# A change to a kernel

A Trainium2 kernel in raw Bass. Each change is traced through the code before it is run; then its result is given, and at the end why.

## The inputs

From the reference program:

~~~python
kernel_name = 'mk_conv_preact_d4_conv_nchw96_45f794'
~~~

The reference program's inputs, by name, type and shape:

~~~text
x: float32 [2, 96, 48, 48]
L0_conv_in_proj_w: float32 [384, 96]
L0_conv_conv_w: float32 [192, 1, 3, 3]
L0_conv_conv_b: float32 [192]
L0_conv_x_proj_w: float32 [4, 38, 192]
L0_conv_dt_proj_w: float32 [4, 192, 6]
L0_conv_dt_proj_b: float32 [4, 192]
L0_conv_A_log: float32 [4, 192, 16]
L0_conv_Ds: float32 [4, 192]
L0_conv_ln_g: float32 [192]
L0_conv_ln_b: float32 [192]
L0_conv_c1_w: float32 [384, 192, 1, 1]
L0_conv_c1_b: float32 [384]
L0_conv_bn1_g: float32 [384]
L0_conv_bn1_b: float32 [384]
L0_conv_bn1_m: float32 [384]
L0_conv_bn1_v: float32 [384]
L0_conv_c2_w: float32 [384, 1, 3, 3]
L0_conv_c2_b: float32 [384]
L0_conv_bn2_g: float32 [384]
L0_conv_bn2_b: float32 [384]
L0_conv_bn2_m: float32 [384]
L0_conv_bn2_v: float32 [384]
L0_conv_c3_w: float32 [96, 384, 1, 1]
L0_conv_c3_b: float32 [96]
L0_conv_se1_w: float32 [48, 96]
L0_conv_se1_b: float32 [48]
L0_conv_se2_w: float32 [96, 48]
L0_conv_se2_b: float32 [96]
L1_conv_weight: float32 [96, 96, 96]
L1_conv_bias: float32 [96]
L1_conv_mask: float32 [96, 96, 96]
L2_conv_diff_metric: float32 [96, 2, 2]
L3_conv_conv0_w: float32 [32, 32, 3, 3]
L3_conv_conv0_b: float32 [32]
L3_conv_conv05_w: float32 [64, 64, 1, 1]
L3_conv_conv05_b: float32 [64]
L3_conv_conv1_w: float32 [64, 64, 1, 1]
L3_conv_conv1_b: float32 [64]
L3_conv_conv2_w: float32 [96, 96, 3, 3]
L3_conv_conv2_b: float32 [96]
L3_conv_alpha_w1: float32 [8, 32]
L3_conv_alpha_b1: float32 [8]
L3_conv_alpha_w2: float32 [1, 8]
L3_conv_alpha_b2: float32 [1]
L3_conv_gfreq_w1: float32 [8, 32]
L3_conv_gfreq_b1: float32 [8]
L3_conv_gfreq_w2: float32 [128, 8]
L3_conv_gfreq_b2: float32 [128]
L3_conv_gsp_w1: float32 [8, 32]
L3_conv_gsp_b1: float32 [8]
L3_conv_gsp_w2: float32 [64, 8]
L3_conv_gsp_b2: float32 [64]
L3_conv_gfft_w1: float32 [8, 32]
L3_conv_gfft_b1: float32 [8]
L3_conv_gfft_w2: float32 [128, 8]
L3_conv_gfft_b2: float32 [128]
~~~

## The kernel

This version passes the check below. Parts that the changes do not touch are left out, as marked.

~~~python
from contextlib import ExitStack
import math
import numpy as np
import concourse.bass as bass
from concourse import mybir
F32 = mybir.dt.float32
BF16 = mybir.dt.bfloat16
I32 = mybir.dt.int32
ALU = mybir.AluOpType
ACT = mybir.ActivationFunctionType
AX = mybir.AxisListType
B, C, H, W = 2, 96, 48, 48
L = H * W
E = 2 * C
T = B * E // 128
R, N = 6, 16
K = 4
CH = 8 * W
NC = L // CH
BANK = 512
SEG = 2 * CH
NSEG = L // SEG
PW = W + 2
LOG_FLOOR = math.log(1e12)
PAIR_ROWS = (C // 2) * C + C // 2
# ... lines 26 to 29 left out
UH = W // 2 + 1
class Steps:
    def __init__(self, eng, sem):
        self.eng, self.sem, self.n = eng, sem, 0
# ... lines 34 to 39 left out
    def sb(name, shape, dt=F32):
        return ctx.enter_context(nc.sbuf_tensor(f"{tag}_{name}", shape, dt))
    def sem(name):
        s = ctx.enter_context(nc.semaphore(f"{tag}_{name}"))
        numbers.append(s.num)
        return s
# ... lines 46 to 63 left out
def banks(ps, first, count):
    return ps[:, first * BANK:(first + count) * BANK].rearrange("p (c n) -> p c n", n=BANK)[:, :, 0:CH]
# ... lines 66 to 69 left out
def group_norm(nc, tag, X, ps, gavg, st, outs, eps=1e-5):
    with ExitStack() as ctx:
        sb, sem = space(nc, ctx, tag)
        bn = sb("bn", [C, B, NC, 6])
        d, sq, var, t1, t2 = (sb(n, [C, B]) for n in ("d", "sq", "var", "t1", "t2"))
        s_dve, s_stat, s_mean, s_spread, s_var, s_inv, s_root = map(
            sem, ("dve", "stat", "mean", "spread", "var", "inv", "root"))
# ... lines 77 to 116 left out
        _, sem = space(nc, ctx, tag)
        s_in = sem("in")
# ... lines 119 to 124 left out
def l0_project(nc, a, XG, ps, XI, Z, ahead):
    with ExitStack() as ctx:
        sb, sem = space(nc, ctx, "l0p")
        w_in = sb("w_in", [C, 2 * E])
        cw = sb("cw", [128, T, TAPS])
        cb = sb("cb", [128, T])
# ... lines 131 to 133 left out
        s_in, s_pad, s_mm, s_ev, s_silu, s_tap, s_first, s_prod, s_sum = map(
            sem, "in pad mm ev silu tap first prod sum".split())
# ... lines 136 to 141 left out
        def _(sp):
            sp.dma_start(w_in[:, :], a["w_in"]).then_inc(s_in, 16)
            sp.dma_start(cw[:, :, :], a["cw"]).then_inc(s_in, 16)
            sp.dma_start(cb[:, :], a["cb"]).then_inc(s_in, 16)
# ... lines 146 to 150 left out
        def _(pe):
            pe.wait_ge(s_in, 48)
            for j in range(2 * T):
                half, t = divmod(j, T)
                for c in range(NC):
# ... lines 156 to 158 left out
                    for lo, hi, w0, b in parts[t]:
                        mm = pe.matmul(ps[lo:hi, (q % 8) * BANK:(q % 8) * BANK + CH],
                                       w_in[:, half * E + w0:half * E + w0 + hi - lo],
                                       XG[:, b, c * CH:(c + 1) * CH], start=True, stop=True)
                    mm.then_inc(s_mm, 1)
        @block.scalar
        def _(act):
            act.wait_ge(s_pad, T)
            act.wait_ge(s_in, 48)
            for j in range(2 * T):
                half, t = divmod(j, T)
                for c in range(NC):
# ... lines 171 to 173 left out
                    if half:
                        act.copy(Z[:, t, c * CH:(c + 1) * CH], src).then_inc(s_ev, 1)
                    else:
                        act.copy(pad[:, t, 1 + 8 * c:9 + 8 * c, 1:1 + W],
                                 src.rearrange("p (h w) -> p h w", w=W)).then_inc(s_ev, 1)
                if not half:
                    act.wait_ge(s_ev, NC * (j + 1))
                    for i in range(SUMS[t] + 1):
                        dy, dx = divmod(i, 3)
# ... lines 183 to 186 left out
                        act.activation(by_image(dst), pad[:, t, dy:dy + H, dx:dx + W], ACT.Copy,
                                       scale=cw[:, t, i:i + 1]).then_inc(s_prod if i else s_first, 1)
            for t in range(T):
                act.wait_ge(s_tap, sum(own[:t + 1]))
                act.activation(XI[:, t, :], acc[:, t, :], ACT.Silu, bias=cb[:, t:t + 1]).then_inc(s_silu, 1)
            act.wait_ge(s_silu, T)
        @block.vector
        def _(dve):
# ... lines 195 to 197 left out
            for t in range(T):
# ... lines 199 to 202 left out
                for n, i in enumerate(range(SUMS[t] + 1, TAPS)):
                    dy, dx = divmod(i, 3)
# ... lines 205 to 219 left out
def l0_rows(nc, a, ps, XI, P, d, w_bc, w_dt, al):
    with ExitStack() as ctx:
        sb, sem = space(nc, ctx, "l0r")
        na = sb("na", [128, K * T, 2 * N])
        bc = sb("bc", [128, 2, L])
        rest = sb("rest", [128, L])
        parts = sb("parts", [128, 2, 3, L], BF16)
        wa, wb, mask = (sb(n, [128, PT, C]) for n in ("wa", "wb", "mask"))
        s_wa, s_wb, s_ma, s_mb, s_pair, s_wout = map(sem, "wa wb ma mb pair wout".split())
        s_bc, s_bce, s_hi, s_mid, s_lo, s_rest, s_na, s_out = map(
            sem, "bc bce hi mid lo rest na out".split())
        block = ctx.enter_context(nc.Block())
        @block.sync
        def _(sp):
            for dst, src, s_done in ((wa, "wa", s_wa), (mask, "ma", s_ma), (wb, "wb", s_wb)):
                sp.dma_start(dst[:, :, :], a[src]).then_inc(s_done, 16)
            sp.wait_ge(s_na, 2)
            sp.dma_start(d["na"].rearrange("g p n -> p g n"), na[:, :, :]).then_inc(s_out, 16)
# ... lines 238 to 243 stand in the diff
                        k, s = 2 * m + r // 2, r % 2
                        sp.dma_start(d["bc"][k, s, i * B * N:(i + 1) * B * N, :],
# ... lines 246 to 252 stand in the diff
            pool.wait_ge(s_wa, 16)
            pool.wait_ge(s_ma, 16)
            pool.tensor_tensor(wa[:, :, :], wa[:, :, :], mask[:, :, :], ALU.mult).then_inc(s_pair, 1)
            pool.wait_ge(s_wb, 16)
            pool.wait_ge(s_mb, 16)
            pool.tensor_tensor(wb[:, :, :], wb[:, :, :], mask[:, :, :], ALU.mult).then_inc(s_pair, 1)
            pool.wait_ge(s_pair, 2)
            pool.tensor_tensor(wa[:, 1:, :], wa[:, 1:, :], wb[:, 1:, :], ALU.add).then_inc(s_pair, 1)
            pool.wait_ge(s_pair, 3)
            pool.tensor_tensor(wa[C:128, 0, :], wa[C:128, 0, :], wb[C:128, 0, :], ALU.add).then_inc(s_pair, 1)
        @block.tensor
        def _(pe):
            for q in range(3 * NC):
                m, c = divmod(q, NC)
                if q >= 8:
                    pe.wait_ge(s_bce, q - 7)
                o = (q % 8) * BANK
                for t in range(T):
                    w = w_bc[:, m, t, :] if m < 2 else w_dt[:, t, :]
                    mm = pe.matmul(ps[0:128 if m < 2 else K * B * R, o:o + CH], w, XI[:, t, c * CH:(c + 1) * CH],
                                   start=(t == 0), stop=(t == T - 1))
                mm.then_inc(s_bc, 1)
        @block.scalar
        def _(act):
            act.mul(na[:, :, 0:N], al[:, :, :], -1.0).then_inc(s_na, 1)
            act.mul(na[:, :, N:2 * N], al[:, :, :], -0.5).then_inc(s_na, 1)
            for m in range(2):
                for c in range(NC):
                    q = m * NC + c
                    act.wait_ge(s_bc, q + 1)
                    for r in range(2):
                        ins = act.copy(scan_order(bc[:, m, :], 2 * m + r)[64 * r:64 * r + 64, 8 * c:8 * c + 8, :],
                                       ps[64 * r:64 * r + 64, (q % 8) * BANK:(q % 8) * BANK + CH]
                                       .rearrange("p (h w) -> p h w", w=W))
                    ins.then_inc(s_bce, 1)
                act.wait_ge(s_bce, NC * (m + 1))
                act.copy(parts[:, m, 0, :], bc[:, m, :]).then_inc(s_hi, 1)
                act.wait_ge(s_rest, m + 1)
                act.copy(parts[:, m, 1, :], rest[:, :]).then_inc(s_mid, 1)
            for c in range(NC):
                q = 2 * NC + c
                act.wait_ge(s_bc, q + 1)
                act.copy(P[:, c * CH:(c + 1) * CH], ps[0:K * B * R, (q % 8) * BANK:(q % 8) * BANK + CH]
                         ).then_inc(s_bce, 1)
        @block.vector
        def _(dve):
            for m in range(2):
# ... lines 300 to 302 left out
                dve.tensor_tensor(rest[:, :], bc[:, m, :], parts[:, m, 0, :], ALU.subtract).then_inc(s_rest, 1)
# ... lines 304 to 306 left out
def l0_steps(nc, ps, XI, P, d, w_up, dtb):
    with ExitStack() as ctx:
        sb, sem = space(nc, ctx, "l0s")
        NS = 4
        HI = L // 2
        x0, e, ln, wm = (sb(n, [128, NS, HI]) for n in ("x0", "e", "ln", "wm"))
        dl, vv = (sb(n, [128, 2, L]) for n in ("dl", "vv"))
        s_up, s_x0, s_ab, s_e, s_ln, s_wm, s_c, s_sumv, s_sump, s_min, s_dl, s_vv = map(
            sem, "up x0 ab e ln wm c sumv sump min dl vv".split())
        s_store = [sem(f"store{i}") for i in range(2)]
# ... lines 317 to 320 left out
        def rows(tile, q):
# ... lines 322 to 324 left out
        def _(sp):
            for g in range(G):
                sp.wait_ge(s_dl, 2 * g + 2)
                sp.dma_start(d["dlt"][g], dl[:, g % 2, :]).then_inc(s_store[g % 2], 16)
# ... lines 329 to 333 left out
        def _(pe):
            for q in range(Q):
# ... lines 336 to 338 left out
                for c in range(3 * half, 3 * half + 3):
                    mm = pe.matmul(ps[:, c * BANK:c * BANK + CH], w_up[:, g, :],
                                   P[:, c * CH:(c + 1) * CH], start=True, stop=True)
                mm.then_inc(s_up, 1)
        @block.scalar
        def _(act):
            act.preload_act_table_set("natural_log_exp_and_others")
            for i in range(Q + 1):
                q = i
                if q < Q:
                    g, half, s = q // 2, q % 2, q % NS
                    b = dtb[:, g // K, g % K:g % K + 1]
# ... lines 351 to 353 left out
                    act.activation(x0[:, s, :].rearrange("p (c n) -> p c n", n=CH), banks(ps, 3 * half, 3),
                                   ACT.Identity, bias=b).then_inc(s_x0, 1)
                    act.activation(e[:, s, :].rearrange("p (c n) -> p c n", n=CH), banks(ps, 3 * half, 3),
                                   ACT.Abs, bias=b).then_inc(s_ab, 1)
                q = i - 1
                if 0 <= q < Q:
                    act.wait_ge(s_ab, q + 1)
                    act.activation(e[:, q % NS, :], e[:, q % NS, :], ACT.Exp, scale=-1.0).then_inc(s_e, 1)
                    act.wait_ge(s_e, q + 1)
                    act.activation(ln[:, q % NS, :], e[:, q % NS, :], ACT.Ln, bias=1.0).then_inc(s_ln, 1)
        @block.vector
        def _(dve):
            n_own = 0
            for i in range(Q + 2):
# ... lines 368 to 372 left out
                if 0 <= q < Q:
                    s = q % NS
                    if by_dve(q):
                        dve.wait_ge(s_c, q + 1)
# ... lines 377 to 384 left out
                if q >= 0:
                    dve.wait_ge(s_dl, q + 1)
                    half = q % 2
                    dve.tensor_tensor(rows(vv, q), by_image(XI[:, q // 2 // K, half * HI:(half + 1) * HI]),
                                      rows(dl, q), ALU.mult).then_inc(s_vv, 1)
                q = i - 1
                if 0 <= q < Q:
# ... lines 392 to 395 left out
                    dve.scalar_tensor_tensor(rows(dl, q), by_image(x0[:, s, :]), 0.0, by_image(ln[:, s, :]),
                                             ALU.max, ALU.add).then_inc(s_dl, 1)
        @block.gpsimd
        def _(pool):
            for q in range(Q):
                s = q % NS
                pool.wait_ge(s_wm, q + 1)
                pool.tensor_tensor(wm[:, s, :], e[:, s, :], wm[:, s, :], ALU.subtract).then_inc(s_c, 1)
                if not by_dve(q):
                    pool.wait_ge(s_c, q + 1)
                    pool.wait_ge(s_ln, q + 1)
                    pool.tensor_tensor(ln[:, s, :], ln[:, s, :], wm[:, s, :], ALU.add).then_inc(s_sump, 1)
# ... lines 408 to 636 stand in the diff
        yk = sb("yk", [128, 3, L])
        Ds = sb("Ds", [128, T, K])
        dsum = sb("dsum", [128, T])
        gb = sb("gb", [128, T, 2])
        avg = sb("avg", [128, 7, 128])
        sq = sb("sq", [128, T, L])
        iv = sb("iv", [128, T, L])
        avgv, selv = sb("avgv", [128, T, B]), sb("selv", [B, T, 128])
        var, root = sb("var", [B, L]), sb("root", [B, L])
        s_in, s_dve, s_mean, s_yc, s_sq, s_var, s_eps, s_inv, s_root, s_rep, s_n, s_aff, s_add = map(
            sem, "in dve mean yc sq var eps inv root rep n aff add".split())
        s_ds, s_ahead = sem("ds"), sem("ahead")
        s_y = [sem(f"y{t}") for t in range(T)]
        s_k = [sem(f"k{i}") for i in range(3)]
        mix = [[(0, 0), (1, 1)], [(0, 2), (1, 3), (2, 4)], [(1, 5), (2, 6)]]
        adds = [(t, k) for t in range(T) for k in range(1, K)]
        block = ctx.enter_context(nc.Block())
        @block.sync
        def _(sp):
            sp.dma_start(Ds[:, :, :], a["Ds"]).then_inc(s_ds, 16)
            for j, (t, k) in enumerate(adds):
                if k == 1:
                    sp.dma_start(Y[:, t, :], d["y"][t * K]).then_inc(s_y[t], 16)
# ... lines 660 to 668 left out
                sp.dma_start(yk[:, j % 3, :], d["y"][t * K + k]).then_inc(s_k[j % 3], 16)
            sp.wait_ge(s_ahead, 16 * len(ahead))
        @block.tensor
        def _(pe):
            pe.wait_ge(s_in, 64)
            for q in range(T * NC):
                t, c = divmod(q, NC)
                if not c:
                    pe.wait_ge(s_add, min(t + 2, T) * (K - 1))
# ... lines 678 to 680 left out
                for m, (f, blk) in enumerate(mix[t]):
                    mm = pe.matmul(ps[:, o:o + CH], avg[:, blk, :], Y[:, f, c * CH:(c + 1) * CH],
                                   start=(m == 0), stop=(m == len(mix[t]) - 1))
                mm.then_inc(s_mean, 1)
            pe.wait_ge(s_sq, T)
            for c in range(NC):
                for t in range(T):
                    mm = pe.matmul(ps[0:B, c * BANK:c * BANK + CH], avgv[:, t, :], sq[:, t, c * CH:(c + 1) * CH],
                                   start=(t == 0), stop=(t == T - 1))
                mm.then_inc(s_var, 1)
            pe.wait_ge(s_eps, NC)
            for q in range(NC * T):
                c, t = divmod(q, T)
# ... lines 694 to 699 left out
        def _(act):
# ... lines 701 to 707 left out
            for q in range(NC * T):
# ... lines 709 to 711 left out
                act.activation(ch, ch, ACT.Identity, scale=gb[:, t, 0:1], bias=gb[:, t, 1:2]).then_inc(s_aff, 1)
        @block.vector
        def _(dve):
# ... lines 715 to 717 left out
            for j, (t, k) in enumerate(adds):
                dve.wait_ge(s_k[j % 3], 16 * (j // 3 + 1))
                if k == 1:
                    dve.wait_ge(s_y[t], 16)
# ... lines 722 to 730 left out
            for q in range(T * NC):
# ... lines 732 to 734 left out
                cs = slice(c * CH, (c + 1) * CH)
                dve.tensor_tensor(iv[:, t, cs], Y[:, t, cs], ps[:, o:o + CH], ALU.subtract).then_inc(s_yc, 1)
            for c in range(NC):
                cs = slice(c * CH, (c + 1) * CH)
                dve.wait_ge(s_var, c + 1)
                dve.tensor_scalar(var[:, cs], ps[0:B, c * BANK:c * BANK + CH], 1e-5, None, ALU.add).then_inc(s_eps, 1)
            for c in range(NC):
                cs = slice(c * CH, (c + 1) * CH)
                dve.wait_ge(s_eps, c + 1)
                dve.reciprocal(root[:, cs], var[:, cs]).then_inc(s_inv, 1)
            def normalise(c):
                for t in range(T):
                    q = c * T + t
                    dve.wait_ge(s_rep, q + 1)
                    cs = slice(c * CH, (c + 1) * CH)
                    dve.tensor_tensor(yk[:, t, cs], ps[:, (q % 8) * BANK:(q % 8) * BANK + CH], iv[:, t, cs], ALU.mult
                                      ).then_inc(s_n, 1)
            for c in range(NC + 1):
                if c < NC:
                    normalise(c)
                if c:
                    cs = slice((c - 1) * CH, c * CH)
# ... lines 757 to 759 left out
def l0_ffn(nc, ps, X, U, acc, w):
# ... lines 761 to 765 left out
    with ExitStack() as ctx:
        sb, sem = space(nc, ctx, "l0f")
# ... lines 768 to 777 left out
        (s_dve, s_inv, s_root, s_bn, s_pad, s_c1, s_ev, s_tap, s_t3, s_c3, s_o, s_m, s_h, s_s1, s_g, s_e
         ) = map(sem, "dve inv root bn pad c1 ev tap t3 c3 o m h s1 g e".split())
        s_first, s_prod, s_sum = map(sem, "first prod sum".split())
# ... lines 781 to 784 left out
        def _(pe):
            def c1_tile(j):
                b, ot = tiles[j]
                for c in range(NC):
                    if j:
                        pe.wait_ge(s_ev, NC * (j - 1) + c + 1)
                    for f, (lo, hi, t) in enumerate(feeds[b]):
                        mm = pe.matmul(ps[:, c * BANK:c * BANK + CH], c1[lo:hi, t, ot * 128:(ot + 1) * 128],
                                       U[lo:hi, t, c * CH:(c + 1) * CH], start=(f == 0), stop=(f == 1))
                    mm.then_inc(s_c1, 1)
            def c3_first():
                pe.wait_ge(s_t3, OT)
                for c in range(NC):
# ... lines 798 to 800 left out
                    for ot in range(OT):
                        mm = pe.matmul(ps[0:C, o:o + CH], c3[:, ot, :], t3[:, ot, c * CH:(c + 1) * CH],
                                       start=(ot == 0), stop=(ot == OT - 1))
                    mm.then_inc(s_c3, 1)
            def c3_second():
                pe.wait_ge(s_ev, 2 * OT * NC)
                for ot in range(OT):
                    pe.wait_ge(s_t3, OT + ot + 1)
                    for c in range(NC):
                        mm = pe.matmul(ps[0:C, c * BANK:c * BANK + CH], c3[:, ot, :], t3[:, ot, c * CH:(c + 1) * CH],
# ... lines 811 to 824 left out
        def _(act):
# ... lines 826 to 829 left out
            def stage(j):
# ... lines 831 to 833 left out
                for c in range(NC):
                    act.wait_ge(s_c1, NC * j + c + 1)
                    act.activation(pad[:, j % 3, 1 + 8 * c:9 + 8 * c, 1:1 + W],
                                   ps[:, c * BANK:c * BANK + CH].rearrange("p (h w) -> p h w", w=W), ACT.Relu,
                                   scale=sc[:, 0, ot:ot + 1], bias=bi[:, 0, ot:ot + 1]).then_inc(s_ev, 1)
                act.wait_ge(s_ev, NC * (j + 1))
                for i in range(SUMS[j] + 1):
# ... lines 841 to 845 left out
                    act.activation(by_image(dst), pad[:, j % 3, dy:dy + H, dx:dx + W], ACT.Copy,
                                   scale=c2[:, ot, i:i + 1]).then_inc(s_prod if i else s_first, 1)
            def finish(j):
# ... lines 849 to 852 left out
                act.activation(t3[:, ot, :], acc[:, j % 3, :], ACT.Relu, scale=sc[:, 1, ot:ot + 1],
                               bias=bi[:, 1, ot:ot + 1]).then_inc(s_t3, 1)
# ... lines 855 to 923 left out
        sb, sem = space(nc, ctx, "l1")
        wa = sb("wa", [128, PT, C])
        bias = sb("bias", [C, 1])
        rows, p = sb("rows", [C, B, PW, W]), sb("p", [C, B, L])
        base = sb("base", [128, 3, L])
        other = sb("other", [128, 3, L])
        prod = sb("prod", [128, 3, L])
        credit = sb("credit", [1, 3])
        s_w, s_edge, s_sum, s_sump, s_p, s_pd, s_prod, s_used, s_out = map(
            sem, "w edge sum sump p pd prod used out".split())
# ... lines 934 to 1023 left out
RAD = KS // 2
DW = W + 2 * RAD
HH = H // 2
HL = HH * W
DT = 2 * B * C // 128
# ... lines 1029 to 1044 left out
    pieces = []
    for g in range(2 * B):
        lo = g * C
# ... lines 1048 to 1053 left out
        sb, sem = space(nc, ctx, "l2")
# ... lines 1055 to 1060 left out
        rows = sb("rows", [128, DT, HH + 2 * RAD, DW])
# ... lines 1062 to 1064 left out
        s_in, s_edge, s_dve, s_r2, s_q, s_ex, s_root, s_kern, s_diag, s_tap, s_ptap, s_pe, s_sum, s_all, s_back = map(
            sem, "in edge dve r2 q ex root kern diag tap ptap pe sum all back".split())
# ... lines 1067 to 1198 left out
O_SP, O_AL, O_FR, O_FF = 0, 2 * C3, 2 * C3 + 1, 2 * C3 + 1 + 4 * C3
GO = O_FF + 4 * C3
BC = B * C3
# ... lines 1202 to 1205 left out
        sb, sem = space(nc, ctx, "l3g")
# ... lines 1207 to 1327 left out
def l3_forward(nc, a, ps, wg, bw, cs, d, tr, xbuf):
    with ExitStack() as ctx:
        sb, sem = space(nc, ctx, "l3f")
# ... lines 1331 to 1337 left out
        M = xbuf[:, 0:2 * H * H].rearrange("p (q j k) -> p q j k", q=2, j=H)
        A2 = sb("A2", [W, BC, 2, H])
        ph = sb("ph", [BC, 2, H, H])
        s_in, s_one, s_mm, s_ev, s_z, s_m, s_dve, s_v, s_out = map(sem, "in one mm ev z m dve v out".split())
# ... lines 1342 to 1450 left out
def l3_inverse(nc, a, ps, X, G0, w0g, d):
    with ExitStack() as ctx:
        sb, sem = space(nc, ctx, "l3i")
# ... lines 1454 to 1464 left out
        s_b0, s_in, s_V, s_edge, s_mm, s_ev, s_sum, s_root, s_fst, s_cf, s_pst, s_c2, s_x = map(
            sem, "b0 in V edge mm ev sum root fst cf pst c2 x".split())
# ... lines 1467 to 1474 left out
        def jobs(kind):
            n = BANK // (2 * H)
            m = BANK // H
            if kind == 1:
                for c in range(0, BC, n):
                    cc = range(c, min(c + n, BC))
                    yield ([(Mu[:, i, :], ih[:, :], (i - c) * 2 * H, 2 * H, True, True) for i in cc], 2 * UH,
                           A4[:, c:c + len(cc), :, :].rearrange("p c i h -> p (c i h)"), ACT.Copy)
            if kind == 2:
                for c in range(0, BC, m):
                    cc = range(c, min(c + m, BC))
# ... lines 1486 to 1490 left out
            if kind == 3:
                for c in range(0, 2 * BC, m):
                    cc = range(c, min(c + m, 2 * BC))
# ... lines 1494 to 1496 left out
            if kind == 4:
                for c in range(0, 2 * BC, m):
                    cc = range(c, min(c + m, 2 * BC))
# ... lines 1500 to 1503 left out
        first = [sum(map(len, phases[:i])) for i in range(len(phases) + 1)]
# ... lines 1505 to 1507 left out
        def _(sp):
# ... lines 1509 to 1515 left out
            sp.wait_ge(s_ev, first[3])
# ... lines 1517 to 1522 left out
            for b in range(B):
                rows = slice(C3 * b, C3 * b + C3)
                sp.wait_ge(s_root, b + 1)
                sp.dma_start(d["o"][0][:, rows, :], P2[:, rows, :]).then_inc(s_pst, 16)
                sp.wait_ge(s_pst, 16 * (b + 1))
                sp.dma_start(interior(cat[C3:2 * C3, b, :, :]),
                             d["o"][0, :, rows, :].rearrange("h c w -> c h w")).then_inc(s_cp[b], 16)
# ... lines 1530 to 1537 left out
        def _(pe):
# ... lines 1539 to 1544 left out
            for i, job in enumerate(phases):
# ... lines 1546 to 1551 left out
                for mms, rows, _, _ in job:
                    bank_free(q)
                    for lhsT, rhs, at, n, start, stop in mms:
                        mm = pe.matmul(ps[0:rows, (q % 8) * BANK + at:(q % 8) * BANK + at + n], lhsT, rhs,
                                       start=start, stop=stop)
                    mm.then_inc(s_mm, 1)
                    q += 1
            pe.wait_ge(s_cf, 16 * B)
            for b in range(B):
                pe.wait_ge(s_cp[b], 16)
                for c in range(NC):
                    bank_free(q)
                    for i in range(TAPS):
                        dy, dx = divmod(i, 3)
                        mm = pe.matmul(ps[0:C, (q % 8) * BANK:(q % 8) * BANK + CH], w2[:, i, :],
                                       cat[:, b, dy + 8 * c:dy + 8 * c + 8, dx:dx + W], start=(i == 0),
                                       stop=(i == TAPS - 1))
                    mm.then_inc(s_c2, 1)
                    q += 1
        @block.scalar
        def _(act):
            def root(b):
                rows = slice(C3 * b, C3 * b + C3)
                act.wait_ge(s_sum, b + 1)
                act.activation(P2[:, rows, :], P2[:, rows, :], ACT.Sqrt, scale=1.0 / (H * W)).then_inc(s_root, 1)
# ... lines 1577 to 1579 left out
            for job in phases:
                for mms, rows, dst, fn in job:
                    act.wait_ge(s_mm, q + 1)
                    n = mms[-1][2] + mms[-1][3]
                    src = ps[0:rows, (q % 8) * BANK:(q % 8) * BANK + n]
                    if fn == ACT.Identity:
                        act.activation(dst, src.rearrange("p (h w) -> p h w", w=W), fn, bias=b0[:, :]
# ... lines 1587 to 1594 left out
        def _(dve):
            for b in range(B):
                rows = slice(C3 * b, C3 * b + C3)
                dve.wait_ge(s_ev, squares[b])
                dve.tensor_tensor(P2[:, rows, :], O[:, rows, 0, :], O[:, rows, 1, :], ALU.add).then_inc(s_sum, 1)
            dve.wait_ge(s_in, 16 * NIN)
            for q in range(B * NC):
                b, c = divmod(q, NC)
# ... lines 1603 to 1606 left out
def l3(nc, a, ps, X, gavg, st):
    d = {"g": nc.dram_tensor("g3", (2 * C3, B, L), F32).ap(), "V": nc.dram_tensor("V", (BC, 2, H, H), F32).ap(),
         "M": nc.dram_tensor("M", (BC, H, 2, UH), F32).ap(), "o": nc.dram_tensor("o3", (2, H, BC, W), F32).ap()}
    with ExitStack() as ctx:
        sb, _ = space(nc, ctx, "l3")
        w0g = sb("w0g", [3 * C3, B, 3, C3])
        G0 = sb("G0", [3 * C3, B, PW, W])
        with ExitStack() as spectral:
# ... lines 1615 to 1617 left out
            cs = sb1("cs", [BC, 2, H])
# ... lines 1619 to 1623 left out
            with ExitStack() as early:
                XG = space(nc, early, "l3x")[0]("XG", [C, B, L])
                group_norm(nc, "gn3", X, ps, gavg, st, [by_image(XG[:, b, :]) for b in range(B)])
                l3_gates(nc, a, ps, st, wg, bw, w0g, cs, d, XG, G0, tr)
            l3_forward(nc, a, ps, wg, bw, cs, d, tr, xbuf)
        l3_inverse(nc, a, ps, X, G0, w0g, d)
def program(nc, a, x, out, layers=(0, 1, 2, 3)):
    with ExitStack() as ctx:
        sb, _ = space(nc, ctx, "net")
        ps = ctx.enter_context(nc.psum_tensor("ps", [128, 8 * BANK], F32))
        X = sb("X", [C, B, L])
        gavg = sb("gavg", [C, C])
        ident = sb("ident", [128, 128])
        st = {"mv": sb("mv", [C, B, 2]), "rstd": sb("rstd", [C, B]), "shift": sb("shift", [C, B])}
        load(nc, "x", [(X[:, :, :], x.rearrange("b c h w -> c b (h w)")), (gavg[:, :], a["gavg"]),
                       (ident[:, :], a["ident"])])
        pairs = nc.dram_tensor("pairs", (128, PT, C), F32).ap()
        if 0 in layers:
            d = {"dlt": nc.dram_tensor("dlt", (K * T, 128, L), F32).ap(),
# ... lines 1643 to 1648 stand in the diff
                Z = sb0("Z", [128, T, L])
                with ExitStack() as early:
                    sb1, _ = space(nc, early, "l0e")
                    XI = sb1("XI", [128, T, L])
                    w = {n: sb1(n, a[n].shape) for n in ("w_bc", "w_dt", "A", "w_up", "dtb")}
                    with ExitStack() as first:
                        XG = space(nc, first, "l0x")[0]("XG", [C, B, L])
                        group_norm(nc, "gn0", X, ps, gavg, st, [by_image(XG[:, b, :]) for b in range(B)])
                        l0_project(nc, a, XG, ps, XI, Z, [(whole(w[n]), a[n]) for n in w])
                    P = sb1("P", [K * B * R, L])
                    l0_rows(nc, a, ps, XI, P, d, w["w_bc"], w["w_dt"], w["A"])
                    l0_steps(nc, ps, XI, P, d, w["w_up"], w["dtb"])
                l0_scan(nc, a, ps, ident, d)
                Y = sb0("Y", [128, T, L])
# ... lines 1663 to 1665 left out
        if 1 in layers:
            with ExitStack() as l1:
                pad = space(nc, l1, "l1g")[0]("pad", [C, B, PW, PW])
                group_norm(nc, "gn1", X, ps, gavg, st, [interior(pad[:, b, :, :]) for b in range(B)])
                d = {"pairs": pairs, "pd": nc.dram_tensor("pd", (2 * C, B, L), F32).ap()}
                l1_pairs(nc, a, ps, X, pad, d)
        if 2 in layers:
            with ExitStack() as l2:
                pad = space(nc, l2, "l2g")[0]("pad", [C, B, DW, DW])
                group_norm(nc, "gn2", X, ps, gavg, st, [interior(pad[:, b, :, :], RAD) for b in range(B)])
                l2_diffuse(nc, a, ps, X, pad, ident)
# ... lines 1677 to 1682 left out
def layout(v):
# ... lines 1684 to 1687 left out
    a["ident"] = np.eye(128, dtype=f)
# ... lines 1689 to 1691 left out
    a["cb"] = row_tiles(v[p + "conv_b"])
# ... lines 1693 to 1695 left out
    w_dt = np.zeros((128, T, K, B, R), f)
    w_up = np.zeros((K, B, R, T, K, 128), f)
    xe = row_tiles(np.ascontiguousarray(np.transpose(xp, (2, 0, 1))))
    de = row_tiles(np.ascontiguousarray(np.transpose(dp, (1, 0, 2))))
    for t in range(T):
        for b in range(B):
            rows = image[t] == b
            for k in range(K):
                w_dt[rows, t, k, b] = xe[rows, t, k, 0:R]
                w_up[k, b][:, t, k, rows] = de[rows, t, k].T
                for s in range(2):
                    o = 64 * (k % 2) + 32 * s + N * b
                    w_bc[rows, k // 2, t, o:o + N] = xe[rows, t, k, R + N * s:R + N * (s + 1)]
# ... lines 1709 to 1712 left out
    sel = np.zeros((T, 3, B, N, N, 128), f)
# ... lines 1714 to 1753 left out
def transform_basis(n):
# ... lines 1755 to 1757 left out
    S = s[idx] + np.diag(np.fft.fft(s).real)
# ... lines 1759 to 1782 left out
    for i, (name, c0, o, n) in enumerate((("gsp", 0, O_SP, 2 * C3), ("alpha", C3, O_AL, 1),
                                          ("gfreq", C3, O_FR, 4 * C3), ("gfft", 2 * C3, O_FF, 4 * C3))):
# ... lines 1785 to 1832 left out
~~~

## The check

Each version is built for the chip and then run in the instruction-level simulator with its race detector on. The run must end, and the outputs must be finite and agree with the reference within bounds. A version can fail by a data race, a semaphore race, a deadlock, NaN or inf, wrong values, a read of memory that it has not written, or a refusal by the build. The simulator fills memory that was never written with NaN and refuses most reads of bytes that still belong to an earlier tile. The race detector takes semaphore waits and drains, with what follows from them, as order. Queue order serves between TensorE's matmuls and transposes, except in the row-tile case below; on another engine it does not order a compute instruction's write after an earlier compute instruction's read, whatever the distance. It also counts as data races, when nothing orders them, two engines on one PSUM bank and 32-partition quadrant, reads included; two matmuls from different row tiles of one tiling mode into one bank and quadrant; and two Pool instructions in which different Q7 cores both read or both write the same 16 partitions, the cores being counted from each operand's start partition. A wait on an engine's compute instruction covers its earlier compute instructions. Most reads of SBUF or PSUM bytes last written under another tensor's name are refused, padding included.

## Change 1, to the kernel above

~~~diff
--- before.py
+++ after.py
@@ -238,6 +238,12 @@
             sp.wait_ge(s_pair, 1)
             sp.dma_start(mask[:, :, :], a["mb"]).then_inc(s_mb, 16)
             for m in range(2):
+                sp.wait_ge(s_bce, NC * (m + 1))
+                for r in range(4):
+                    k, b = 2 * m + r // 2, r % 2
+                    lo = 64 * (r // 2) + 32 + N * b
+                    sp.dma_start(d["cf"][k, 3 * b:3 * b + 3, :, :].rearrange("r n l -> n r l"),
+                                 bc[lo:lo + N, m, :].unsqueeze(1).to_broadcast([N, 3, L])).then_inc(s_out, 16)
                 for i, s_part in enumerate((s_hi, s_mid, s_lo)):
                     sp.wait_ge(s_part, m + 1)
                     for r in range(4):
@@ -246,7 +252,7 @@
                                      parts[32 * r:32 * r + 32, m, i, :]).then_inc(s_out, 16)
             sp.wait_ge(s_pair, 4)
             sp.dma_start(d["pairs"], wa[:, :, :]).then_inc(s_wout, 16)
-            sp.wait_ge(s_out, 16 * 25)
+            sp.wait_ge(s_out, 16 * 33)
             sp.wait_ge(s_wout, 16)
         @block.gpsimd
         def _(pool):
@@ -408,229 +414,214 @@
 def l0_scan(nc, a, ps, ident, d):
     with ExitStack() as ctx:
         sb, sem = space(nc, ctx, "l0c")
-        NR, NDA, NHV, NHP = 6, 4, 4, 2
-        SPAN = 6
+        NR, NDA, NHV, NHP, NCB = 6, 2, 2, 4, 4
         AHEAD = 3
         dlt, v, S, y = (sb(n, [128, 2, SEG]) for n in ("dlt", "v", "S", "y"))
         Bp, Cp = (sb(n, [3 * B * N, 2, SEG], BF16) for n in ("Bp", "Cp"))
         sel = sb("sel", [3 * B * N, 2, N * 128], BF16)
         na = sb("na", [128, 2, 2 * N])
-        da = sb("da", [128, NDA, SEG])
         r = sb("r", [128, NR, SEG])
         h = sb("h", [128, N, SEG])
         hcv = sb("hcv", [128, NHV, SEG])
         hcp = sb("hcp", [128, NHP, SEG])
-        cs = sb("cs", [128, NHP, SEG])
-        credit = sb("credit", [128, 8])
+        cb = sb("cb", [128, NCB, SEG])
         floor = sb("floor", [128, 1])
         s_in = [sem(f"in{i}") for i in range(2)]
         s_sel = [sem(f"sel{i}") for i in range(2)]
         s_yout = [sem(f"yout{i}") for i in range(2)]
-        s_scan, s_ub, s_hv, s_hp, s_cc, s_y, s_evac = map(sem, ("scan", "ub", "hv", "hp", "cc", "y", "evac"))
+        s_cb = [sem(f"cb{i}") for i in range(NCB)]
+        s_scan, s_ub, s_hv, s_hp, s_y, s_evac = map(sem, ("scan", "ub", "hv", "hp", "y", "evac"))
         s_a, s_tanh, s_w, s_b, s_c, s_S, s_init = map(sem, ("a", "tanh", "w", "b", "c", "S", "init"))
-        HP0 = 6
-        PB, PC, PY = 0, 2, 4
+        PB, PC, PY, PDA = 0, SEG, 2 * SEG, 3 * SEG
         block = ctx.enter_context(nc.Block())
-        U = 2 * NSEG
+        U = T * K * NSEG
         J = U * N
         NLOAD = 5
-        def nest(eng):
-            return eng.Fori(0, T), eng.Fori(0, K // 2)
         def by_pool(j):
-            return j % 3 == 2
+            return j % 3 != 0
         def dve_steps(j):
-            return 2 * (j // 3) + j % 3
-        def chunks(ap):
-            return ap.rearrange("p (c n) -> p c n", n=CH)
+            return (j + 2) // 3
+        def pool_steps(j):
+            return j - dve_steps(j)
+        def place(u):
+            t, k = divmod(u // NSEG, K)
+            return t, k, u % NSEG * SEG
+        def pieces(at):
+            cut = (at // BANK + 1) * BANK
+            return ((at, cut), (cut, at + SEG))
+        da = [ps[:, PDA + i * SEG:PDA + (i + 1) * SEG] for i in range(NDA)]
+        b_all, c_all, y_all = (ps[:, o:o + SEG] for o in (PB, PC, PY))
         @block.sync
         def _(sp):
-            lt, lq = nest(sp)
-            with lt as t, lq as q:
-                for u in range(U):
-                    g = t * (2 * U) + q * U + u
-                    kt = t * K + q * 2 + u // NSEG
-                    c0 = (u % NSEG) * SEG
-                    i = u % 2
-                    sp.wait_ge(s_evac, g + 1)
-                    sp.dma_start(dlt[:, i, :], d["dlt"][kt, :, c0:c0 + SEG]).then_inc(s_in[i], 16)
-                    sp.dma_start(na[:, i, :], d["na"][kt]).then_inc(s_in[i], 16)
-                    sp.dma_start(Bp[:, i, :], d["bc"][q * 2 + u // NSEG, 0, :, c0:c0 + SEG]).then_inc(s_in[i], 16)
-                    if u < 2:
-                        sp.dma_start(sel[:, i, :], a["sel"][t]).then_inc(s_sel[i], 16)
-                    sp.dma_start(v[:, i, :], d["v"][kt, :, c0:c0 + SEG]).then_inc(s_in[i], 16)
-                    sp.dma_start(Cp[:, i, :], d["bc"][q * 2 + u // NSEG, 1, :, c0:c0 + SEG]).then_inc(s_in[i], 16)
+            def loads(u):
+                t, k, c0 = place(u)
+                i = u % 2
+                if u >= 2:
+                    sp.wait_ge(s_evac, u - 1)
+                if u % (K * NSEG) == 0:
+                    sp.dma_start(sel[:, t % 2, :], a["sel"][t]).then_inc(s_sel[t % 2], 16)
+                sp.dma_start(dlt[:, i, :], d["dlt"][t * K + k, :, c0:c0 + SEG]).then_inc(s_in[i], 16)
+                sp.dma_start(na[:, i, :], d["na"][t * K + k]).then_inc(s_in[i], 16)
+                sp.dma_start(Bp[:, i, :], d["bc"][k, 0, :, c0:c0 + SEG]).then_inc(s_in[i], 16)
+                sp.dma_start(v[:, i, :], d["v"][t * K + k, :, c0:c0 + SEG]).then_inc(s_in[i], 16)
+                sp.dma_start(Cp[:, i, :], d["bc"][k, 1, :, c0:c0 + SEG]).then_inc(s_in[i], 16)
+            loads(0)
+            for j in range(J):
+                u, n = divmod(j, N)
+                if by_pool(j):
+                    t, k, c0 = place(u)
+                    p = pool_steps(j)
+                    if p >= NCB:
+                        sp.wait_ge(s_hp, p - NCB + 1)
+                    for i in range(2):
+                        sp.dma_start(cb[64 * i:64 * i + 64, p % NCB, :],
+                                     d["cf"][k, 2 * t + i, n:n + 1, c0:c0 + SEG].to_broadcast([64, SEG])
+                                     ).then_inc(s_cb[p % NCB], 16)
+                if n == (0 if u == 0 else 8) and u + 1 < U:
+                    loads(u + 1)
             for i in range(2):
-                sp.wait_ge(s_in[i], 16 * NLOAD * K * T * NSEG // 2)
-                sp.wait_ge(s_sel[i], 16 * 2 * T)
+                sp.wait_ge(s_in[i], 16 * NLOAD * U // 2)
+                sp.wait_ge(s_sel[i], 16 * (T + 1 - i) // 2)
+            for i in range(NCB):
+                sp.wait_ge(s_cb[i], 32 * pool_steps(J) // NCB)
         @block.tensor
         def _(pe):
-            lt, lq = nest(pe)
-            with lt as t, lq as q:
-                base = t * (2 * J) + q * J
-                vbase = t * (2 * dve_steps(J)) + q * dve_steps(J)
-                pbase = t * (2 * J // 3) + q * (J // 3)
-                segs = t * (2 * U) + q * U
-                def spread(rows, first, j, done):
-                    i, n = (j // N) % 2, j % N
-                    for c in range(2):
-                        mm = pe.matmul(ps[:, (first + c) * BANK:(first + c) * BANK + CH],
-                                       sel[:, i, n * 128:(n + 1) * 128], rows[:, i, c * CH:(c + 1) * CH],
-                                       start=True, stop=True)
-                    mm.then_inc(done, 1)
-                def b_rows(j):
-                    u = j // N
-                    if j % N == 0:
-                        pe.wait_ge(s_in[u % 2], (t * U + q * (U // 2) + u // 2 + 1) * (16 * NLOAD))
-                        if u < 2:
-                            pe.wait_ge(s_sel[u], (t * 2 + q + 1) * 16)
-                    pe.wait_ge(s_ub, base + j + 1)
-                    spread(Bp, PB, j, s_b)
-                def c_rows(j):
-                    if j % 3 == 0:
-                        pe.wait_ge(s_cc, pbase + j // 3 + 1)
-                    else:
-                        pe.wait_ge(s_hv, vbase + dve_steps(j))
-                    spread(Cp, PC, j, s_c)
-                def add_y(j):
-                    u, n = j // N, j % N
-                    if n == 0:
-                        pe.wait_ge(s_evac, segs + u + 1)
-                    if by_pool(j):
-                        pe.wait_ge(s_hp, pbase + j // 3 + 1 + HP0)
-                        hc = hcp[:, (j // 3) % NHP, :]
-                    else:
-                        pe.wait_ge(s_hv, vbase + dve_steps(j) + 1)
-                        hc = hcv[:, dve_steps(j) % NHV, :]
-                    for c in range(2):
-                        o = (PY + 2 * (u % 2) + c) * BANK
-                        mm = pe.matmul(ps[:, o:o + CH], ident[:, :], hc[:, c * CH:(c + 1) * CH],
-                                       start=(n == 0), stop=(n == N - 1))
-                    mm.then_inc(s_y, 1)
-                for j in range(AHEAD + 1):
-                    b_rows(j)
-                for j in range(J + 3):
-                    if j + AHEAD + 1 < J:
-                        b_rows(j + AHEAD + 1)
-                    if j < J:
-                        c_rows(j)
-                    if j >= 3:
-                        add_y(j - 3)
+            def spread(rows, at, j, done):
+                i, n = (j // N) % 2, j % N
+                t = j // (N * NSEG * K)
+                for lo, hi in pieces(at):
+                    mm = pe.matmul(ps[:, lo:hi], sel[:, t % 2, n * 128:(n + 1) * 128], rows[:, i, lo - at:hi - at],
+                                   start=True, stop=True)
+                mm.then_inc(done, 1)
+            def b_rows(j):
+                u = j // N
+                if j % N == 0:
+                    pe.wait_ge(s_in[u % 2], (u // 2 + 1) * (16 * NLOAD))
+                    t = u // (K * NSEG)
+                    pe.wait_ge(s_sel[t % 2], 16 * (t // 2 + 1))
+                if j:
+                    pe.wait_ge(s_ub, j)
+                spread(Bp, PB, j, s_b)
+            def c_rows(j):
+                if j:
+                    pe.wait_ge(s_hv, dve_steps(j))
+                spread(Cp, PC, j, s_c)
+            def add_y(j):
+                u, n = divmod(j, N)
+                if n == 0 and u:
+                    pe.wait_ge(s_evac, u)
+                if by_pool(j):
+                    pe.wait_ge(s_hp, pool_steps(j) + 1)
+                    hc = hcp[:, pool_steps(j) % NHP, :]
+                else:
+                    pe.wait_ge(s_hv, dve_steps(j) + 1)
+                    hc = hcv[:, dve_steps(j) % NHV, :]
+                for lo, hi in pieces(PY):
+                    mm = pe.matmul(ps[:, lo:hi], ident[:, :], hc[:, lo - PY:hi - PY],
+                                   start=(n == 0), stop=(n == N - 1))
+                mm.then_inc(s_y, 1)
+            for j in range(AHEAD + 1):
+                b_rows(j)
+            for j in range(J + 3):
+                if j + AHEAD + 1 < J:
+                    b_rows(j + AHEAD + 1)
+                if j < J and not by_pool(j):
+                    c_rows(j)
+                if j >= 3:
+                    add_y(j - 3)
         @block.vector
         def _(dve):
             dve.memset(floor[:, :], 0.5 * LOG_FLOOR).then_inc(s_init, 1)
-            for i, (s, n) in enumerate(((s_scan, NR), (s_ub, 1), (s_cc, 1), (s_hp, HP0), (s_y, SPAN), (s_evac, 2),
-                                        (s_yout[0], 16), (s_yout[1], 16))):
-                dve.memset(credit[:, i:i + 1], 0.0).then_inc(s, n)
-            lt, lq = nest(dve)
-            with lt as t, lq as q:
-                base = t * (2 * J) + q * J
-                pbase = t * (2 * J // 3) + q * (J // 3)
-                segs = t * (2 * U) + q * U
-                loads = t * U + q * (U // 2)
-                def cumsum(u):
-                    i = u % 2
-                    dve.wait_ge(s_in[i], (loads + u // 2 + 1) * (16 * NLOAD))
-                    if u % NSEG:
-                        dve.wait_ge(s_S, segs + u)
-                        init = S[:, 1 - i, SEG - 1:SEG]
-                    else:
-                        init = 0.0
-                    dve.tensor_tensor_scan(S[:, i, :], dlt[:, i, :], dlt[:, i, :], init, ALU.add, ALU.bypass
-                                           ).then_inc(s_S, 1)
-                def b_r(j):
-                    dve.wait_ge(s_tanh, base + j + 1)
-                    dve.wait_ge(s_b, base + j + 1)
-                    rj = chunks(r[:, j % NR, :])
-                    dve.scalar_tensor_tensor(rj, rj, 1.0, banks(ps, PB, 2), ALU.add, ALU.mult).then_inc(s_ub, 1)
-                def times_c(j):
-                    dve.wait_ge(s_scan, base + j + NR + 1)
-                    dve.wait_ge(s_c, base + j + 1)
-                    dve.wait_ge(s_y, base + j + 1)
-                    dve.tensor_tensor(chunks(hcv[:, dve_steps(j) % NHV, :]), banks(ps, PC, 2), chunks(h[:, j % N, :]),
-                                      ALU.mult).then_inc(s_hv, 1)
-                cumsum(0)
-                for j in range(AHEAD):
-                    b_r(j)
-                for j in range(J):
-                    u, n = j // N, j % N
-                    if j + AHEAD < J:
-                        b_r(j + AHEAD)
-                    if j and not by_pool(j - 1):
-                        times_c(j - 1)
-                    if n == 10 and u + 1 < U:
-                        cumsum(u + 1)
-                    dve.wait_ge(s_a, base + j + 1)
-                    dve.wait_ge(s_w, base + j + 1)
-                    if u % NSEG:
-                        init = h[:, n, SEG - 1:SEG]
-                    else:
-                        init = 0.0
-                    dve.tensor_tensor_scan(h[:, n, :], da[:, j % NDA, :], r[:, j % NR, :], init, ALU.mult, ALU.add
-                                           ).then_inc(s_scan, 1)
-                assert by_pool(J - 1)
+            def cumsum(u):
+                i = u % 2
+                dve.wait_ge(s_in[i], (u // 2 + 1) * (16 * NLOAD))
+                if u % NSEG:
+                    dve.wait_ge(s_S, u)
+                    init = S[:, 1 - i, SEG - 1:SEG]
+                else:
+                    init = 0.0
+                dve.tensor_tensor_scan(S[:, i, :], dlt[:, i, :], dlt[:, i, :], init, ALU.add, ALU.bypass
+                                       ).then_inc(s_S, 1)
+            def b_r(j):
+                dve.wait_ge(s_tanh, j + 1)
+                dve.wait_ge(s_b, j + 1)
+                rj = r[:, j % NR, :]
+                dve.scalar_tensor_tensor(rj, rj, 1.0, b_all, ALU.add, ALU.mult).then_inc(s_ub, 1)
+            def times_c(j):
+                dve.wait_ge(s_scan, j + 1)
+                dve.wait_ge(s_c, dve_steps(j) + 1)
+                if j >= 3 * NHV:
+                    dve.wait_ge(s_y, j - 3 * NHV + 1)
+                dve.tensor_tensor(hcv[:, dve_steps(j) % NHV, :], c_all, h[:, j % N, :], ALU.mult).then_inc(s_hv, 1)
+            cumsum(0)
+            for j in range(AHEAD):
+                b_r(j)
+            for j in range(J):
+                u, n = divmod(j, N)
+                if j + AHEAD < J:
+                    b_r(j + AHEAD)
+                if j and not by_pool(j - 1):
+                    times_c(j - 1)
+                if n == 10 and u + 1 < U:
+                    cumsum(u + 1)
+                dve.wait_ge(s_a, j + 1)
+                dve.wait_ge(s_w, j + 1)
+                init = h[:, n, SEG - 1:SEG] if u % NSEG else 0.0
+                dve.tensor_tensor_scan(h[:, n, :], da[j % NDA], r[:, j % NR, :], init, ALU.mult, ALU.add
+                                       ).then_inc(s_scan, 1)
+            assert by_pool(J - 1)
         @block.gpsimd
         def _(pool):
-            lt, lq = nest(pool)
-            with lt as t, lq as q:
-                base = t * (2 * J) + q * J
-                pbase = t * (2 * J // 3) + q * (J // 3)
-                for j in range(J + AHEAD + 1):
-                    if j < J:
-                        if j % N == 0:
-                            pool.wait_ge(s_in[(j // N) % 2], (t * U + q * (U // 2) + j // N // 2 + 1) * (16 * NLOAD))
-                        pool.wait_ge(s_ub, base + j + 2)
-                        pool.tensor_tensor(r[:, j % NR, :], r[:, j % NR, :], v[:, (j // N) % 2, :], ALU.mult
-                                           ).then_inc(s_w, 1)
-                    e = j - AHEAD - 1
-                    if e >= 0 and by_pool(e):
-                        pool.wait_ge(s_scan, base + e + NR + 1)
-                        pool.wait_ge(s_cc, pbase + e // 3 + 2)
-                        pool.wait_ge(s_y, base + e + 1)
-                        pool.tensor_tensor(hcp[:, (e // 3) % NHP, :], cs[:, (e // 3) % NHP, :], h[:, e % N, :],
-                                           ALU.mult).then_inc(s_hp, 1)
+            for j in range(J + AHEAD + 1):
+                if j < J:
+                    if j % N == 0:
+                        pool.wait_ge(s_in[(j // N) % 2], (j // N // 2 + 1) * (16 * NLOAD))
+                    pool.wait_ge(s_ub, j + 1)
+                    pool.tensor_tensor(r[:, j % NR, :], r[:, j % NR, :], v[:, (j // N) % 2, :], ALU.mult
+                                       ).then_inc(s_w, 1)
+                e = j - AHEAD - 1
+                if e >= 0 and by_pool(e):
+                    p = pool_steps(e)
+                    pool.wait_ge(s_scan, e + 1)
+                    pool.wait_ge(s_cb[p % NCB], 32 * (p // NCB + 1))
+                    if e >= 6:
+                        pool.wait_ge(s_y, e - 5)
+                    pool.tensor_tensor(hcp[:, p % NHP, :], cb[:, p % NCB, :], h[:, e % N, :], ALU.mult
+                                       ).then_inc(s_hp, 1)
         @block.scalar
         def _(act):
             act.wait_ge(s_init, 1)
-            lt, lq = nest(act)
-            with lt as t, lq as q:
-                base = t * (2 * J) + q * J
-                pbase = t * (2 * J // 3) + q * (J // 3)
-                segs = t * (2 * U) + q * U
-                def store(u):
-                    i = u % 2
-                    act.wait_ge(s_y, base + (u + 1) * N + SPAN)
-                    act.wait_ge(s_yout[i], (t * U + q * (U // 2) + u // 2 + 1) * 16)
-                    act.activation(chunks(y[:, i, :]), banks(ps, PY + 2 * i, 2), ACT.Copy, scale=0.5
-                                   ).then_inc(s_evac, 1)
-                    act.wait_ge(s_evac, segs + u + 3)
-                    kt = t * K + q * 2 + u // NSEG
-                    c0 = (u % NSEG) * SEG
-                    act.dma_start(d["y"][kt, :, c0:c0 + SEG], y[:, i, :]).then_inc(s_yout[i], 16)
-                for j in range(J + 6):
-                    u, n, i = j // N, j % N, (j // N) % 2
-                    if j < J:
-                        if n == 0:
-                            act.wait_ge(s_in[i], (t * U + q * (U // 2) + u // 2 + 1) * (16 * NLOAD))
-                            act.wait_ge(s_S, segs + u + 1)
-                        act.wait_ge(s_scan, base + j + 1)
-                        act.activation(r[:, j % NR, :], S[:, i, :], ACT.Tanh, bias=floor[:, :],
-                                       scale=na[:, i, N + n:N + n + 1]).then_inc(s_tanh, 1)
-                    e = j - 2
-                    if 0 <= e < J:
-                        ie, ne = (e // N) % 2, e % N
-                        act.wait_ge(s_scan, base + e + 1 + NR - NDA)
-                        act.activation(da[:, e % NDA, :], dlt[:, ie, :], ACT.Exp,
-                                       scale=na[:, ie, ne:ne + 1]).then_inc(s_a, 1)
-                    e = j - 5
-                    if 0 <= e < J and by_pool(e):
-                        act.wait_ge(s_c, base + e + 1)
-                        act.wait_ge(s_hp, pbase + e // 3 + 1 + HP0 - NHP)
-                        act.copy(chunks(cs[:, (e // 3) % NHP, :]), banks(ps, PC, 2)).then_inc(s_cc, 1)
-                    if n == 8 and 0 < u < U:
-                        store(u - 1)
-                store(U - 1)
+            def store(u):
+                i = u % 2
+                act.wait_ge(s_y, (u + 1) * N)
+                if u >= 2:
+                    act.wait_ge(s_yout[i], u // 2 * 16)
+                act.activation(y[:, i, :], y_all, ACT.Copy, scale=0.5).then_inc(s_evac, 1)
+                act.wait_ge(s_evac, u + 1)
+                t, k, c0 = place(u)
+                act.dma_start(d["y"][t * K + k, :, c0:c0 + SEG], y[:, i, :]).then_inc(s_yout[i], 16)
+            LAG = NR - NDA
+            for j in range(J + LAG):
+                u, n, i = j // N, j % N, (j // N) % 2
+                e = j - LAG
+                if e >= 0:
+                    ie, ne = (e // N) % 2, e % N
+                    if e >= NDA:
+                        act.wait_ge(s_scan, e - NDA + 1)
+                    act.activation(da[e % NDA], dlt[:, ie, :], ACT.Exp, scale=na[:, ie, ne:ne + 1]).then_inc(s_a, 1)
+                if j < J:
+                    if n == 0:
+                        act.wait_ge(s_in[i], (u // 2 + 1) * (16 * NLOAD))
+                        act.wait_ge(s_S, u + 1)
+                    if j >= NR:
+                        act.wait_ge(s_scan, j - NR + 1)
+                    act.activation(r[:, j % NR, :], S[:, i, :], ACT.Tanh, bias=floor[:, :],
+                                   scale=na[:, i, N + n:N + n + 1]).then_inc(s_tanh, 1)
+                if n == 6 and 0 < u < U:
+                    store(u - 1)
+            store(U - 1)
             for i in range(2):
-                act.wait_ge(s_yout[i], 16 * (K * T * NSEG // 2 + 1))
+                act.wait_ge(s_yout[i], 16 * U // 2)
 def l0_norm(nc, a, ps, Z, Y, d, ahead):
     with ExitStack() as ctx:
         sb, sem = space(nc, ctx, "l0n")
@@ -1643,6 +1634,7 @@
                  "v": nc.dram_tensor("v", (K * T, 128, L), F32).ap(),
                  "y": nc.dram_tensor("y", (K * T, 128, L), F32).ap(),
                  "na": nc.dram_tensor("na", (K * T, 128, 2 * N), F32).ap(),
+                 "cf": nc.dram_tensor("cf", (K, 2 * T, N, L), F32).ap(),
                  "pairs": pairs, "bc": nc.dram_tensor("bc", (K, 2, 3 * B * N, L), BF16).ap()}
             with ExitStack() as l0:
                 sb0, _ = space(nc, l0, "l0")
~~~

### Trace

1. The diff in order. With H=W=48: L=2304, CH=384, NC=6, SEG=768, NSEG=3, T=3, K=4, N=16.
 - l0_rows sync: eight new DMAs store C rows of `bc` to `d["cf"]`, behind `s_bce`; the final `s_out` count goes from 25 to 33 units.
 - l0_scan buffers: `da` moves from SBUF to PSUM, `cs` and `credit` go, `cb` (4 slots) arrives, `hcv` has 2 slots and `hcp` 4. PSUM is now addressed by column: PB=0, PC=768, PY=1536, PDA=2304.
 - l0_scan control: loops are unrolled over U=36 units and J=576 steps, credits become `if` guards, and Pool takes the steps with j % 3 != 0.
 - sync, tensor, vector, gpsimd and scalar are rewritten for that; `s_cc` goes and `s_cb[4]` arrives.
 - program: DRAM tensor `cf` of shape (4, 6, 16, 2304).

2. l0_rows stores. `sp.wait_ge(s_bce, NC * (m + 1))` is 6 for m=0 and 12 for m=1, so all ACT copies into `bc[:, m, :]` are complete. For r=3, m=1: k=3, b=1, lo=64+32+16=112, rows 112..127, destination `cf[3, 3:6]`. `layout` puts s=1 rows at `64 * (k % 2) + 32 * s + N * b`, which agrees. The source has partitions in dim 0 and a repeated middle dim, and a source may repeat. Old count: 1 + 2·3·4 = 25; adding 2·4 = 8 gives 33, as written.

3. SBUF space. Removed per partition: da 4, old hcv 4, hcp 2, cs 2 = 12 SEG slots. Added: hcv 2, hcp 4, cb 4 = 10. The total shrinks, so there is no space question.

4. PSUM map, with 512 columns to a bank.
 - `b_all` 0..768: bank 0 and the first half of bank 1.
 - `c_all` 768..1536: the second half of bank 1, and bank 2.
 - `y_all` 1536..2304: bank 3 and the first half of bank 4.
 - `da[0]` 2304..3072: the second half of bank 4, and bank 5.
 - `da[1]` 3072..3840: bank 6 and part of bank 7.
 `pieces(768)` gives (768,1024) and (1024,1536), so no matmul crosses a bank. Bank 1 is now shared by B and C rows, and bank 4 by y and da[0]. The removed layout gave them whole banks. The Trainium skill states that two engines on one bank and quadrant at once collide even at disjoint columns, so each sharing needs an order.

5. Operands. `b_r` takes r (SBUF) and b_all (PSUM); `times_c` takes c_all (PSUM) and h (SBUF); the state scan takes da (PSUM) and r (SBUF). Each has one PSUM input. Pool reads only `cb`, `h`, `r` and `v`, all in SBUF. ACT writes fp32 to PSUM. All are legal.

6. Bank 1, first trip: can PE write C rows while DVE reads B rows?
 - PE prologue: b_rows(0)..b_rows(3). Iteration j=0 issues b_rows(4), after `pe.wait_ge(s_ub, j)` with value 4, then c_rows(0). Since `if j: pe.wait_ge(s_hv, ...)`, c_rows(0) has no wait.
 - DVE: b_r(0..2) before the loop, b_r(3) in iteration 0, then scan 0. Iteration 1 starts with b_r(4), which waits `s_b` 5 and `s_tanh` 5.
 - `s_b` reaches 5 when b_rows(4) is complete. DVE then reads columns 0..768, including bank 1. PE's next instruction writes columns 768..1024, in bank 1.
 - Nothing makes b_r(4) wait for c_rows(0): it waits on `s_b`, not `s_c`. Nothing makes c_rows(0) wait for b_r(4): its last wait was `s_ub` 4, which is b_r(3). The pair is unordered on all four quadrants.

7. The opposite direction: PE writing B rows while DVE reads C rows.
 - DVE iteration 1 runs b_r(4), then times_c(0), which waits `s_c` 1 and reads columns 768..1536.
 - PE iteration 1 issues b_rows(5) after `s_ub` 5, which is the completion of b_r(4). It writes (512,768), in bank 1.
 - times_c(0) follows b_r(4) on DVE, so the wait for `s_ub` 5 does not cover it; its own increment is on `s_hv`. PE first waits on `s_hv` 1 in iteration 3 (c_rows(3), with dve_steps(3)=1), after b_rows(5), b_rows(6) and b_rows(7). add_y starts only at j=3. So b_rows(5) and times_c(0) are unordered too.
 - Middle trip, jj=301: times_c(300) against b_rows(305). PE's latest `s_hv` wait before b_rows(305) covers times_c(297). The same opening recurs every third step.

8. Bank 4: ACT writes da[0] for even e, DVE reads it in the scan, and PE accumulates y into columns 2048..2304. add_y(0) waits `s_hv` 1, implying scan 0 and exp(0). exp(2) writes da[0] after `s_scan` 1, and nothing relates its completion to add_y(0): add_y(0) waits only for times_c(0), while exp(2) waits only for scan 0. This is another unordered pair, PE write against ACT write.

9. Could a deadlock come before these?
 - scan j needs exp(j), which ACT issues in its iteration j+4. tanh(j+3) there waits only `s_scan` j-2.
 - store(u-1) at ACT iteration 16u+6 needs add_y(16u-1), at PE iteration 16u+2, after b_rows(16u+6), which wants b_r(16u+5). tanh(16u+5) and exp(16u+1) were issued by ACT iteration 16u+5, so it drains.
 - SP's loads(u+1) at step n=8 waits `s_evac` u, which is store(u-1); the cb rows needed until then are already issued.
 - Final `s_cb`: 384 Pool steps / 4 · 32 = 3072 each, matching two DMAs per step. No cycle is found.

10. Slot reuse in SBUF. hcv has 2 slots: times_c(6) waits `s_y` 1, add_y(0) having read slot 0. hcp has 4 slots: Pool step e=7 (p=4) waits `s_y` 2, covering step 1 (p=0). cb slot reuse waits `s_hp` p-3. Scan j+16 overwriting h after Pool's read is ordered by `s_w`, since a wait covers earlier Pool instructions. These hold.

11. Weighing. Dataflow and counts are consistent, so a build refusal or a hang is unlikely. Packing PSUM by column put B with C in bank 1 and y with da[0] in bank 4, without waits separating PE, DVE and ACT. The pair of step 6 is met first, in the first iteration of PE, and no wait closes it; steps 7 and 8 add more. The forecast is a data race report, a PSUM bank conflict.

Verdict before the run: it fails with a data race (chance of passing: 3 in 100).

### Result

The version failed with a data race.

~~~text
PsumBankConflict: PSUM bank conflict (core 0): DVE READ(ps) and the earlier PE WRITE(ps) both use PSUM bank 1, partitions 0-31, and nothing orders them: the earlier instruction is PE instruction #187 and engine DVE is only synchronized with PE instructions through #186.
Prior Instruction I-2718 :  PE Matmult out=[dt.float32@ps_set+768:[[4096, 128], [1, 256]]] in=[dt.bfloat16@l0c_Cp_set:[[1536, 96], [1, 256]], dt.bfloat16@l0c_sel_set:[[4096, 96], [1, 128]]] start_tensor_calc=True stop_tensor_calc=True tile_size=(128, 128) tile_position=(0, 0) 
Current Instruction I-6861 : DVE TensorScalarPtr wait:S[l0c_b]>=5 out=[dt.float32@l0c_r_set+3072:[[4608, 128], [1, 768]]] in=[dt.float32@l0c_r_set+3072:[[4608, 128], [1, 768]], 1, dt.float32@ps_set:[[4096, 128], [1, 768]]] op0=AluOpType.add reverse0=False op1=AluOpType.mult reverse1=False apply_transpose=False is_tensor_scalar_addr=False is_scalar_tensor_tensor=True is_tensor_tensor_scan=False negate_second_output=False  update:S[l0c_ub]++1
~~~

## Trying a fix

Step 6 found it: b_r(4), waiting l0c_b>=5, reads bank 1 beside c_rows(0), PE #187 at ps+768. Steps 7 and 8 share the cure: bank-aligned spans, with da[1] in SBUF because five need ten banks. Separately, s_sel[1] gets 16 but its final wait asks 24.

~~~diff
--- before.py
+++ after.py
@@ -426,4 +426,5 @@
         hcp = sb("hcp", [128, NHP, SEG])
         cb = sb("cb", [128, NCB, SEG])
+        da_sb = sb("da", [128, SEG])
         floor = sb("floor", [128, 1])
         s_in = [sem(f"in{i}") for i in range(2)]
@@ -433,5 +434,5 @@
         s_scan, s_ub, s_hv, s_hp, s_y, s_evac = map(sem, ("scan", "ub", "hv", "hp", "y", "evac"))
         s_a, s_tanh, s_w, s_b, s_c, s_S, s_init = map(sem, ("a", "tanh", "w", "b", "c", "S", "init"))
-        PB, PC, PY, PDA = 0, SEG, 2 * SEG, 3 * SEG
+        PB, PC, PY, PDA = 0, 2 * BANK, 4 * BANK, 6 * BANK
         block = ctx.enter_context(nc.Block())
         U = T * K * NSEG
@@ -450,5 +451,5 @@
             cut = (at // BANK + 1) * BANK
             return ((at, cut), (cut, at + SEG))
-        da = [ps[:, PDA + i * SEG:PDA + (i + 1) * SEG] for i in range(NDA)]
+        da = [ps[:, PDA:PDA + SEG], da_sb[:, :]]
         b_all, c_all, y_all = (ps[:, o:o + SEG] for o in (PB, PC, PY))
         @block.sync
@@ -482,5 +483,5 @@
             for i in range(2):
                 sp.wait_ge(s_in[i], 16 * NLOAD * U // 2)
-                sp.wait_ge(s_sel[i], 16 * (T + 1 - i) // 2)
+                sp.wait_ge(s_sel[i], 16 * ((T + 1 - i) // 2))
             for i in range(NCB):
                 sp.wait_ge(s_cb[i], 32 * pool_steps(J) // NCB)
~~~

B, C, y and da[0] now own banks 0-1, 2-3, 4-5 and 6-7, where s_ub, s_hv, s_evac and s_scan already order each reuse. The SBUF total becomes 11 SEG slots against the 12 removed, so it fits. The final s_sel waits become 32 and 16, the amounts loaded. What remains is a same-engine write after read or a slot count that the first report hid; none was found on recounting h, r, S, hcv, hcp and cb. Chance of passing: 88 in 100.

The patched version passed the check.

The run confirms that the patched version passes, though it was not run on a chip. It tests all the hunks together, so the bank moves and the `s_sel` wait are not proven apart. The patch cures both faults without an added wait. It gives up half of the move of `da` into PSUM. "The SBUF total becomes 11 SEG slots" is false: 11 counts the added slots alone.

## Why change 1 failed

The check counts unordered accesses of two engines to one bank and quadrant as a race, and the Trainium skill's page on PSUM says that such accesses collide when they overlap in time, even at disjoint columns. The page says hardware raises `PSUM_COLLISION` and colliding reads mostly return wrong data, so overlap on a chip would do harm. Before the change, B, C and each y slot had two whole banks, and `da` lay in SBUF. Separately, a wait above all the increments ever made never returns.

The trace in hindsight. The forecast was right. Step 6 decided it, with the exact pair.

Step 4: "The removed layout gave them whole banks" is false for `da[0]`, which lay in SBUF.

Step 8: "nothing relates its completion to add_y(0)" is false for exp(2). b_rows(7), issued before add_y(0), waits `s_ub` 7; b_r(6) waits tanh(6), which follows exp(2). Bank 4 remained exposed through exp(4), which waits only `s_scan` 3 (not run).

Steps 9 and 11: "No cycle is found", "counts are consistent" and a hang "unlikely" miss `16 * (T + 1 - i) // 2`, whose wait for i = 1 would hang at the end (not run alone). Step 9 also places tanh(j+3) in ACT iteration j+4; it is issued in iteration j+3, with the wait value as given.

To carry over. When PSUM regions are repacked by column, list which regions share a 2 KiB bank and a quadrant, and find what orders each pair of engines there. Evaluate every rewritten final wait for each index against the increments actually made.
